# A change to a kernel

A Trainium2 kernel in raw Bass. Each change is traced through the code before it is run; then its result is given, and at the end why.

## The inputs

The reference program's inputs, by name, type and shape:

~~~text
x: float32 [4, 512, 512]
ctx_2048: float32 [4, 512, 512]
mask_1x1xSxS2_fc1: float32 [1, 1, 512, 512]
mask_Bx1xSxS2_ff1: float32 [4, 1, 512, 512]
L0_xattn_ln1_s: float32 [512]
L0_xattn_ln1_b: float32 [512]
L0_xattn_w_qkv: float32 [512, 1536]
L0_xattn_b_qkv: float32 [1536]
L0_xattn_w_ao: float32 [512, 512]
L0_xattn_b_ao: float32 [512]
L0_xattn_ln2_s: float32 [512]
L0_xattn_ln2_b: float32 [512]
L0_xattn_w_q: float32 [512, 512]
L0_xattn_b_q: float32 [512]
L0_xattn_w_kv: float32 [512, 1024]
L0_xattn_b_kv: float32 [1024]
L0_xattn_w_co: float32 [512, 512]
L0_xattn_b_co: float32 [512]
L0_xattn_ln3_s: float32 [512]
L0_xattn_ln3_b: float32 [512]
L0_xattn_w1: float32 [512, 2048]
L0_xattn_b1: float32 [2048]
L0_xattn_w2: float32 [2048, 512]
L0_xattn_b2: float32 [512]
L1_xattn_w_q: float32 [512, 512]
L1_xattn_w_k: float32 [512, 512]
L1_xattn_w_v: float32 [512, 512]
L1_xattn_w_o: float32 [512, 512]
L1_xattn_alpha: float32 []
~~~

## The kernel

This version passes the check below. Parts that the changes do not touch are left out, as marked.

~~~python
from contextlib import ExitStack
import concourse.bass as bass
from concourse import mybir
F32 = mybir.dt.float32
F32R = mybir.dt.float32r
ALU = mybir.AluOpType
ACT = mybir.ActivationFunctionType
P = 128
B, S, H = 4, 512, 512
NH, HD = 16, 32
T = S // P
C = H // P
FF = 4 * H
M = FF // P
GH = P // HD
G = NH // GH
TILES = NH * T
EPS = 1e-5
HI, LO = 0, 1
PASSES = ((HI, HI), (LO, HI), (HI, LO))
def wait(eng, sem, value):
    if not isinstance(value, int) or value > 0:
        eng.wait_ge(sem, value)
def hold(dve, sem, value, cell):
    wait(dve, sem, value)
    dve.memset(cell, 0.0)
# ... lines 27 to 30 left out
class Place:
    def __init__(self, nc, ctx, phase):
        self.nc, self.ctx, self.phase, self.sems = nc, ctx, phase, []
    def sb(self, name, shape, dt=F32):
        return self.ctx.enter_context(self.nc.sbuf_tensor(f"{self.phase}_{name}", shape, dt))
    def sem(self, name):
        self.sems.append(self.ctx.enter_context(self.nc.semaphore(f"{self.phase}_{name}")))
        return self.sems[-1]
# ... lines 39 to 46 left out
def tiles(x, b):
    return x[b, :, :].rearrange("(t p) n -> p t n", p=P)
def row(v, n):
    return v.rearrange("(a n) -> a n", a=1).broadcast_to([P, n])
def project_phase(nc, name, ps, ident, x, norm, transposed, natural, scratch):
    blocks = [w for w, _, _ in transposed] + [w for w, _ in natural]
    nb, nt = len(blocks), len(transposed)
    outs = nb * G
    with ExitStack() as ctx, ExitStack() as work:
        pl = Place(nc, ctx, name)
        staged = pl.sb("staged", [P, nb, C, H])
        w = pl.sb("w", [P, nb, 2, C, H], F32R)
        xt = pl.sb("xt", [P, T, H])
        xh = pl.sb("xh", [P, T, H]) if norm else xt
# ... lines 61 to 65 left out
        held = pl.sb("held", [P, 1])
# ... lines 67 to 70 left out
        bcol = pl.sb("bcol", [P, max(nt, 1), G])
# ... lines 72 to 88 left out
        stored = [pl.sem(f"stored{i}") for i in range(4)]
        turn_bank = lambda n: ps[:, n % 2, :]
        made_bank = lambda n: ps[:, 4 + n % 4, :]
        block = work.enter_context(nc.Block())
        @block.sync
        def _(sp):
# ... lines 95 to 99 left out
            sp.dma_start(xt[:], tiles(x, 0)).then_inc(x_in, 16)
            for to, src in loads:
                sp.dma_start(to, src).then_inc(w_in, 16)
            def step(b):
                if not isinstance(b, int):
# ... lines 105 to 108 left out
                    sp.dma_start(xt[:], tiles(x, b)).then_inc(x_in, 16)
                for n in range(outs):
                    wait(sp, ready, b * outs + n + 1)
                    blk, g = divmod(n, G)
                    if blk < nt:
                        to = scratch["heads"][transposed[blk][2], b, g, :, :, :]
                        sp.dma_start(to.rearrange("k p n -> p k n"), out[:, n % 4].bitcast(F32))\
                          .then_inc(stored[n % 4], 16)
                    else:
                        sp.dma_start(scratch["v"][b, :, g, :], out[:, n % 4, 0, :].bitcast(F32))\
                          .then_inc(stored[n % 4], 16)
            over_batch(sp, step)
            for s in stored:
                sp.wait_ge(s, 16 * B * outs // 4)
        @block.scalar
        def _(act):
            n_in = 16 * (nb + nt + len(natural) + (2 if norm else 0))
            act.wait_ge(w_in, n_in)
            for i in range(nb):
                act.activation(w[:, i, HI], staged[:, i], ACT.Copy).then_inc(w_hi, 1)
            act.wait_ge(eps_set, 1)
            def step(b):
# ... lines 131 to 133 left out
                for c in range(C):
# ... lines 135 to 140 left out
                    else:
                        act.activation(full[:, c % 2], turn_bank(c), ACT.Copy).then_inc(full_done, 1)
                for n in range(nt * G):
                    blk, g = divmod(n, G)
                    use = b * (outs // 4) + n // 4
                    wait(act, stored[n % 4], 16 * use)
                    act.wait_ge(made, b * outs + n + 1)
                    act.activation(out[:, n % 4, HI], made_bank(n), ACT.Identity, bias=bcol[:, blk, g:g + 1])\
# ... lines 149 to 151 left out
        def _(dve):
            dve.memset(eps[:], EPS).then_inc(eps_set, 1)
            dve.wait_ge(w_in, 16 * (nb + nt + len(natural) + (2 if norm else 0)))
            for i in range(nb):
                dve.wait_ge(w_hi, i + 1)
                dve.tensor_tensor(w[:, i, LO], staged[:, i], w[:, i, HI].bitcast(F32), ALU.subtract)\
                   .then_inc(w_lo, 1)
            def step(b):
                dve.wait_ge(x_in, 16 * b + 16)
                if norm:
                    done = b * (2 * T + 1)
                    for t in range(T):
                        dve.bn_stats(stats[:, t, :], xt[:, t, :]).then_inc(stat, 1)
                    hold(dve, stat, done + T, held[:, 0:1])
# ... lines 166 to 171 left out
                    for t in range(T):
                        dve.tensor_scalar(xh[:, t, :], xt[:, t, :], mv[:, t, 0:1], rstd[:, t:t + 1],
                                          ALU.subtract, ALU.mult).then_inc(normed, 1)
                wait(dve, made, b * outs)
                for c in range(C):
                    n = b * C + c
                    dve.wait_ge(full_done, n + 1)
                    dve.tensor_copy(xT[:, HI, c], full[:, c % 2]).then_inc(hi_done, 1)
                    dve.wait_ge(hi_done, n + 1)
                    dve.tensor_tensor(xT[:, LO, c], full[:, c % 2], xT[:, HI, c].bitcast(F32), ALU.subtract)\
                       .then_inc(cut, 1)
                for n in range(outs):
                    blk, g = divmod(n, G)
                    use = b * (outs // 4) + n // 4
                    if blk < nt:
                        dve.wait_ge(rounded, b * nt * G + n + 1)
                        dve.scalar_tensor_tensor(out[:, n % 4, LO], made_bank(n), bcol[:, blk, g:g + 1],
                                                 out[:, n % 4, HI].bitcast(F32), ALU.add, ALU.subtract)\
                           .then_inc(ready, 1)
                    else:
                        wait(dve, stored[n % 4], 16 * use)
                        dve.wait_ge(made, b * outs + n + 1)
                        dve.tensor_tensor(out[:, n % 4, 0].bitcast(F32), made_bank(n), brow[:], ALU.add)\
                           .then_inc(ready, 1)
            over_batch(dve, step)
        @block.tensor
        def _(pe):
            def step(b):
                for c in range(C):
                    n = b * C + c
                    wait(pe, full_done, n - 1)
                    if c == 0:
                        if norm:
                            pe.wait_ge(normed, b * T + T)
                        else:
                            pe.wait_ge(x_in, 16 * b + 16)
                    for t in range(T):
                        mm = pe.transpose(turn_bank(c)[:, t * P:(t + 1) * P], xh[:, t, c * P:(c + 1) * P], ident[:])
                    mm.then_inc(turned, 1)
                pe.wait_ge(cut, b * C + C)
                pe.wait_ge(w_lo, nb)
                for n in range(outs):
                    blk, g = divmod(n, G)
                    wait(pe, ready, b * outs + n - 3)
                    k = 0
                    for c in range(C):
                        for a, m in PASSES:
                            part = slice(g * P, (g + 1) * P)
                            if blk < nt:
                                lhsT, rhs = w[:, blk, a, c, part], xT[:, m, c, :]
                            else:
                                lhsT, rhs = xT[:, a, c, part], w[:, blk, m, c, :]
                            mm = pe.matmul(made_bank(n), lhsT, rhs, start=(k == 0), stop=(k == 3 * C - 1))
                            k += 1
                    mm.then_inc(made, 1)
            over_batch(pe, step)
        work.close()
        pl.clear_sems()
def attention_phase(nc, name, ps, ident, scratch, q_slot, k_slot, mask, w_o, b_o, x, x_out):
    per_seq_mask = mask.shape[0] == B
    SLOTS = 8
    RING = 8
    BANKS = 3
    ADD_LAG = 1
    LAG = 4
    TAKE_LAG = LAG - 1
    with ExitStack() as ctx, ExitStack() as work:
        pl = Place(nc, ctx, name)
        qs = pl.sb("qs", [3 * HD, SLOTS, S], F32R)
        ks = pl.sb("ks", [3 * HD, SLOTS, S], F32R)
        v = pl.sb("v", [P, T, H])
        msk = pl.sb("msk", [P, T, S])
        away = pl.sb("away", [P, T, S])
        tile = pl.sb("tile", [P, RING, S])
        least = pl.sb("least", [P, RING])
        held = pl.sb("held", [P, 2])
        rowsum = pl.sb("rowsum", [P, 2, GH, T])
        inv = pl.sb("inv", [P, GH, T])
        spread = pl.sb("spread", [P, T, GH, HD])
        ones = pl.sb("ones", [P, GH, HD])
        scale = pl.sb("scale", [P, S])
        pT = pl.sb("pT", [P, 2, GH, T, S])
        cn = pl.sb("cn", [P, S])
        cT = pl.sb("cT", [P, 2, G, S], F32R)
        w = pl.sb("w", [P, 2, C, H], F32R)
        xt = pl.sb("xt", [P, T, H])
        brow = pl.sb("brow", [P, H])
        xo = pl.sb("xo", [P, 2, H])
        staged = pT[:, 0, :, 0, :]
# ... lines 261 to 267 stand in the diff
        added = pl.sem("added")
        probs = pl.sem("probs")
        turned = pl.sem("turned")
        taken = pl.sem("taken")
        ones_set = pl.sem("ones_set")
        inv_done = pl.sem("inv_done")
        spread_done = pl.sem("spread_done")
        scale_turned = pl.sem("scale_turned")
        scale_done = pl.sem("scale_done")
        ctx_made = pl.sem("ctx_made")
        ctx_done = pl.sem("ctx_done")
        ctx_hi, ctx_lo = pl.sem("ctx_hi"), pl.sem("ctx_lo")
        with_bias = pl.sem("with_bias")
        out_made = pl.sem("out_made")
        out_ready = pl.sem("out_ready")
        stored = [pl.sem(f"stored{i}") for i in range(2)]
# ... lines 284 to 290 stand in the diff
        def over_sequences(eng, step, late):
            step(0, None)
            with eng.Fori(1, B) as b:
# ... lines 294 to 319 stand in the diff
                    q, k = (scratch["heads"][n, b, g, :, mine, :] for n in (q_slot, k_slot))
                    sp.dma_start(qs[0:2 * HD, s].bitcast(F32), q)\
                      .then_inc(head_in[s], 16)
                    sp.dma_start(qs[2 * HD:3 * HD, s].bitcast(F32), q[HI]).then_inc(head_in[s], 16)
                    sp.dma_start(ks[0:HD, s].bitcast(F32), k[HI]).then_inc(head_in[s], 16)
                    sp.dma_start(ks[HD:3 * HD, s].bitcast(F32), k).then_inc(head_in[s], 16)
# ... lines 326 to 334 stand in the diff
            for s in stored:
                sp.wait_ge(s, 16 * B * T // 2)
        @block.gpsimd
        def _(pool):
            def spread_group(b, g):
                wait(pool, inv_done, b * G + g + 1)
                wait(pool, scale_turned, b * G + g)
                for t in range(T):
                    pool.tensor_tensor(spread[:, t], inv[:, :, t:t + 1].broadcast_to([P, GH, HD]), ones[:],
                                       ALU.mult).then_inc(spread_done, 1)
            def rest_of_group(b, g):
                wait(pool, ctx_hi, b * G + g + 1)
                pool.tensor_tensor(cT[:, LO, g], cn[:], cT[:, HI, g].bitcast(F32), ALU.subtract).then_inc(ctx_lo, 1)
            def late(b, i):
                if i == 4:
                    spread_group(b, G - 1)
                if i == 8:
                    rest_of_group(b, G - 1)
            def step(b, before):
                if before is not None:
                    late(before, 4)
                    late(before, 8)
                for g in range(G - 1):
                    spread_group(b, g)
                    rest_of_group(b, g)
                wait(pool, x_in, 16 * b + 16)
                for t in range(T):
                    pool.tensor_tensor(xt[:, t, :], xt[:, t, :], brow[:], ALU.add).then_inc(with_bias, 1)
            pool.memset(ones[:], 1.0).then_inc(ones_set, 1)
            pool.wait_ge(ones_set, 1)
            pool.wait_ge(w_in, 32)
            over_sequences(pool, step, late)
# ... lines 367 to 381 stand in the diff
                if n % (GH * T) == 0:
                    wait(act, ctx_made, b * G + g - 1)
                act.wait_ge(turned, b * TILES + n + 1)
                act.activation(pT[:, g % 2, j, :, t * P:(t + 1) * P],
                               turn_bank(n).rearrange("p (k q) -> p k q", k=T), ACT.Copy).then_inc(taken, 1)
            def late(b, i):
                if i < TAKE_LAG:
                    take(b, TILES - TAKE_LAG + i)
                if i < GH * T:
                    end_group(b, G - 1, i)
            def step(b, before):
                for i in range(TILES):
                    h, t = divmod(i, T)
                    g, j = divmod(h, GH)
                    if t == 0 and j == 0:
                        wait(act, inv_done, b * G + g - 1)
                    act.wait_ge(added, b * TILES + i + 1)
                    act.activation(tile[:, i % RING], tile[:, i % RING], ACT.Exp, scale=-1.0,
                                   bias=least[:, i % RING:i % RING + 1],
                                   accum_out=rowsum[:, g % 2, j, t:t + 1]).then_inc(probs, 1)
                    if before is not None:
                        late(before, i)
                    if i >= TAKE_LAG:
# ... lines 405 to 410 stand in the diff
            over_sequences(act, step, late)
        @block.vector
        def _(dve):
            def add(b, n):
                t = n % T
                dve.tensor_tensor_reduce(out=tile[:, n % RING], in0=tile[:, n % RING], in1=away[:, t, :],
# ... lines 417 to 427 stand in the diff
                    dve.tensor_tensor(cn[:], ctx_bank, scale[:], ALU.mult).then_inc(ctx_done, 1)
            def out_tile(b, t):
# ... lines 430 to 464 stand in the diff
                    if i >= GH * T:
                        end_group(b, i // (GH * T) - 1, i % (GH * T))
            dve.wait_ge(w_hi, 1)
            dve.tensor_tensor(w[:, LO], staged, w[:, HI].bitcast(F32), ALU.subtract).then_inc(w_lo, 1)
            step(0, None)
            with dve.Fori(1, B) as b:
                step(b, b - 1)
            last_adds(B - 1)
            for i in range(TILES):
                late(B - 1, i)
        @block.tensor
        def _(pe):
            def turn(b, n):
                wait(pe, taken, b * TILES + last_user(n) + 1)
                wait(pe, probs, b * TILES + n + 1)
                for k in range(T):
# ... lines 481 to 524 stand in the diff
                    s = h % SLOTS
                    if t == 0:
                        use = b * (NH // SLOTS) + h // SLOTS + 1
                        pe.wait_ge(head_in[s], 64 * use)
                    wait(pe, masked, b * TILES + last_user(i) + 1)
                    pe.matmul(score_bank(i), qs[:, s, t * P:(t + 1) * P], ks[:, s, :], start=True, stop=True)\
                      .then_inc(scores, 1)
                    if before is not None:
                        late(before, i)
                    if i >= LAG:
                        turn(b, i - LAG)
                    if i >= GH * T:
                        end_group(b, i // (GH * T) - 1, i % (GH * T))
            over_sequences(pe, step, late)
        work.close()
        pl.clear_sems()
def mlp_phase(nc, name, ps, ident, x, norm, w1, b1, w2, b2, x_out):
    with ExitStack() as ctx, ExitStack() as work:
        pl = Place(nc, ctx, name)
        w1s = pl.sb("w1s", [P, 2, C, FF], F32R)
        w2s = pl.sb("w2s", [P, 2, M, H], F32R)
        staged = pl.sb("staged", [P, 2, FF])
        xt = pl.sb("xt", [P, T, H])
        stats = pl.sb("stats", [P, T, 6])
        mv = pl.sb("mv", [P, T, 2])
        std = pl.sb("std", [P, T])
        rstd = pl.sb("rstd", [P, T])
        eps = pl.sb("eps", [P, 1])
        held = pl.sb("held", [P, 1])
        ln_s = pl.sb("ln_s", [P, C])
        ln_b = pl.sb("ln_b", [P, C])
        b1c = pl.sb("b1c", [P, M])
        brow = pl.sb("brow", [P, H])
        xT = pl.sb("xT", [P, 2, C, S], F32R)
        gel = pl.sb("gel", [P, 2, S])
        hT = pl.sb("hT", [P, 2, 2, S], F32R)
        xo = pl.sb("xo", [P, 2, H])
        xh = staged[:, 0].rearrange("p (t n) -> p t n", t=T)
        full = staged[:, 1, 0:2 * S].rearrange("p (a n) -> p a n", a=2)
        par_in = pl.sem("par_in")
        staged_in = [pl.sem(f"staged_in{i}") for i in range(2)]
        w_hi, w_lo = pl.sem("w_hi"), pl.sem("w_lo")
        x_in, eps_set, stat, std_done = (pl.sem(n) for n in ("x_in", "eps_set", "stat", "std_done"))
        normed, turned, full_done, hi_done, cut = (pl.sem(n) for n in ("normed", "turned", "full_done", "hi_done", "cut"))
        hid_made = pl.sem("hid_made")
        gel_done = pl.sem("gel_done")
        gel_hi = pl.sem("gel_hi")
        gel_cut = pl.sem("gel_cut")
        hid_used = pl.sem("hid_used")
        with_bias = pl.sem("with_bias")
        out_ready = pl.sem("out_ready")
        stored = [pl.sem(f"stored{i}") for i in range(2)]
        turn_bank = lambda n: ps[:, n % 2, :]
        hid_bank = lambda n: ps[:, 2 + n % 2, :]
        out_bank = lambda t: ps[:, 4 + t, :]
        PIECES = 2 * C
        w1_piece = lambda n, part: w1s[:, part, n, :]
        w2_piece = lambda n, part: w2s[:, part, (n - C) * T:(n - C + 1) * T, :].rearrange("p m n -> p (m n)")
        piece = lambda n, part: w1_piece(n, part) if n < C else w2_piece(n, part)
        block = work.enter_context(nc.Block())
        @block.sync
        def _(sp):
            for n in range(PIECES):
                wait(sp, w_lo, n - 1)
                if n < C:
                    src = w1[n * P:(n + 1) * P, :]
                    to = staged[:, n % 2]
                else:
                    src = w2[(n - C) * FF // C:(n - C + 1) * FF // C, :].rearrange("(m p) n -> p m n", p=P)
                    to = staged[:, n % 2].rearrange("p (m n) -> p m n", n=H)
                sp.dma_start(to, src).then_inc(staged_in[n % 2], 16)
                if n == 0:
                    for to, src in ((ln_s[:], norm[0]), (ln_b[:], norm[1]),
                                    (b1c[:], b1), (brow[:], row(b2, H))):
                        sp.dma_start(to, src).then_inc(par_in, 16)
            def step(b):
                wait(sp, out_ready, b * T)
                sp.dma_start(xt[:], tiles(x, b)).then_inc(x_in, 16)
                for t in range(T):
                    sp.wait_ge(out_ready, b * T + t + 1)
                    sp.dma_start(x_out[b, t * P:(t + 1) * P, :], xo[:, t % 2, :]).then_inc(stored[t % 2], 16)
            over_batch(sp, step)
            for s in stored:
                sp.wait_ge(s, 16 * B * T // 2)
        @block.gpsimd
        def _(pool):
            def step(b):
                pool.wait_ge(normed, b * T + T)
                for t in range(T):
                    pool.tensor_tensor(xt[:, t, :], xt[:, t, :], brow[:], ALU.add).then_inc(with_bias, 1)
# ... lines 615 to 617 left out
        def _(act):
            act.wait_ge(par_in, 64)
            act.wait_ge(eps_set, 1)
            for n in range(PIECES):
                act.wait_ge(staged_in[n % 2], 16 * (n // 2 + 1))
                act.activation(piece(n, HI), staged[:, n % 2], ACT.Copy).then_inc(w_hi, 1)
# ... lines 624 to 641 left out
        def _(dve):
            dve.memset(eps[:], EPS).then_inc(eps_set, 1)
            for n in range(PIECES):
                dve.wait_ge(w_hi, n + 1)
                dve.tensor_tensor(piece(n, LO), staged[:, n % 2], piece(n, HI).bitcast(F32), ALU.subtract)\
                   .then_inc(w_lo, 1)
            dve.wait_ge(w_lo, PIECES)
            def step(b):
                done = b * (2 * T + 1)
                dve.wait_ge(x_in, 16 * b + 16)
                for t in range(T):
                    dve.bn_stats(stats[:, t, :], xt[:, t, :]).then_inc(stat, 1)
                hold(dve, stat, done + T, held[:, 0:1])
# ... lines 655 to 660 left out
                for t in range(T):
                    dve.tensor_scalar(xh[:, t, :], xt[:, t, :], mv[:, t, 0:1], rstd[:, t:t + 1],
                                      ALU.subtract, ALU.mult).then_inc(normed, 1)
                wait(dve, hid_made, b * M)
                for c in range(C):
                    n = b * C + c
                    dve.wait_ge(full_done, n + 1)
                    dve.tensor_copy(xT[:, HI, c], full[:, c % 2]).then_inc(hi_done, 1)
                    dve.wait_ge(hi_done, n + 1)
                    dve.tensor_tensor(xT[:, LO, c], full[:, c % 2], xT[:, HI, c].bitcast(F32), ALU.subtract)\
                       .then_inc(cut, 1)
                for m in range(M):
# ... lines 673 to 675 left out
                    dve.tensor_copy(hT[:, m % 2, HI], gel[:, m % 2]).then_inc(gel_hi, 1)
                    dve.wait_ge(gel_hi, n + 1)
                    dve.tensor_tensor(hT[:, m % 2, LO], gel[:, m % 2], hT[:, m % 2, HI].bitcast(F32), ALU.subtract)\
# ... lines 679 to 681 left out
                for t in range(T):
                    wait(dve, stored[t % 2], 16 * (b * (T // 2) + t // 2))
                    dve.tensor_tensor(xo[:, t % 2], out_bank(t), xt[:, t, :], ALU.add).then_inc(out_ready, 1)
            over_batch(dve, step)
        @block.tensor
        def _(pe):
            pe.wait_ge(w_lo, PIECES)
            def step(b):
                pe.wait_ge(normed, b * T + T)
                for c in range(C):
                    wait(pe, full_done, b * C + c - 1)
                    for t in range(T):
                        mm = pe.transpose(turn_bank(c)[:, t * P:(t + 1) * P], xh[:, t, c * P:(c + 1) * P], ident[:])
                    mm.then_inc(turned, 1)
                pe.wait_ge(cut, b * C + C)
                for m in range(M + 2):
                    if m < M:
                        wait(pe, gel_done, b * M + m - 1)
                        n = 0
                        for c in range(C):
                            for a, r in PASSES:
                                mm = pe.matmul(hid_bank(m), w1s[:, a, c, m * P:(m + 1) * P], xT[:, r, c, :],
                                               start=(n == 0), stop=(n == 3 * C - 1))
                                n += 1
                        mm.then_inc(hid_made, 1)
                    k = m - 2
                    if k >= 0:
                        if k == 0:
                            wait(pe, out_ready, b * T)
                        pe.wait_ge(gel_cut, b * M + k + 1)
                        for t in range(T):
                            for n, (a, r) in enumerate(PASSES):
                                mm = pe.matmul(out_bank(t), hT[:, k % 2, a, t * P:(t + 1) * P], w2s[:, r, k, :],
                                               start=(k == 0 and n == 0), stop=(k == M - 1 and n == 2))
                        mm.then_inc(hid_used, 1)
# ... lines 717 to 719 left out
def last_phase(nc, name, ps, ident, x, enc, w_q, w_k, w_v, w_o, alpha, x_out):
    with ExitStack() as ctx, ExitStack() as work:
        pl = Place(nc, ctx, name)
# ... lines 723 to 727 left out
        xt = pl.sb("xt", [P, 2, T, H])
# ... lines 729 to 736 left out
        pT = pl.sb("pT", [P, 2, 2, T, P], F32R)
        xo = pl.sb("xo", [P, 2, H])
# ... lines 739 to 755 left out
        out_ready = pl.sem("out_ready")
        stored = [pl.sem(f"stored{i}") for i in range(2)]
        N_PRE = 3 * C
        bank2 = lambda n: ps[:, n % 2, :]
        bank4 = lambda n: ps[:, 4 + n % 4, :]
        score_bank = lambda t: ps[:, 2 + t % 2, :]
        block = work.enter_context(nc.Block())
        @block.sync
        def _(sp):
# ... lines 765 to 767 left out
            def step(b):
                wait(sp, turned, b * 2 * C)
                sp.dma_start(xt[:, 1], tiles(enc, b)).then_inc(e_in, 16)
                wait(sp, out_ready, b * T)
                sp.dma_start(xt[:, 0], tiles(x, b)).then_inc(x_in, 16)
                for t in range(T):
                    sp.wait_ge(out_ready, b * T + t + 1)
                    sp.dma_start(x_out[b, t * P:(t + 1) * P, :], xo[:, t % 2, :]).then_inc(stored[t % 2], 16)
            over_batch(sp, step)
            for s in stored:
                sp.wait_ge(s, 16 * B * T // 2)
        @block.scalar
        def _(act):
            for n in range(N_PRE):
                i, c = divmod(n, C)
                act.wait_ge(pre_made, n + 1)
                to = woT[:, c, :] if i == 0 else (kq, vo)[i - 1][:, HI, c, :]
                act.activation(to, bank4(n), ACT.Copy).then_inc(pre_hi, 1)
            def step(b):
                for n in range(2 * C):
# ... lines 788 to 790 left out
                    act.activation(xT[:, 1 - n // C, HI, n % C], bank2(n), ACT.Copy).then_inc(turn_hi, 1)
                for n in range(2 * C):
# ... lines 793 to 795 left out
                    to = gT[:, HI, n, :] if n < C else u[:, HI, n - C, :]
                    act.activation(to, bank4(n), ACT.Copy).then_inc(made_hi, 1)
# ... lines 798 to 803 left out
                for t in range(T):
                    wait(act, delta, b * T + t - 1)
                    act.wait_ge(p_turned, b * T + t + 1)
                    act.activation(pT[:, t % 2, HI].rearrange("p k q -> p (k q)"), bank2(t), ACT.Copy)\
# ... lines 808 to 810 left out
        def _(dve):
            dve.wait_ge(w_in, 80)
            for n in range(C, N_PRE):
# ... lines 814 to 816 left out
                dve.tensor_tensor(w[:, LO, c, :], bank4(n), w[:, HI, c, :].bitcast(F32), ALU.subtract)\
                   .then_inc(pre_done, 1)
            def step(b):
                for n in range(2 * C):
                    which = 1 - n // C
                    dve.wait_ge(turn_hi, b * 2 * C + n + 1)
                    dve.tensor_tensor(xT[:, which, LO, n % C], bank2(n), xT[:, which, HI, n % C].bitcast(F32),
                                      ALU.subtract).then_inc(cut, 1)
                for n in range(2 * C):
                    dve.wait_ge(made_hi, b * 2 * C + n + 1)
                    to = gT[:, :, n, :] if n < C else u[:, :, n - C, :]
                    dve.tensor_tensor(to[:, LO], bank4(n), to[:, HI].bitcast(F32), ALU.subtract).then_inc(made_cut, 1)
                for t in range(T):
                    dve.wait_ge(scores, b * T + t + 1)
                    wait(dve, p_turned, b * T)
                    dve.tensor_scalar(sc[:, t], score_bank(t), -float(H) ** -0.5, None, ALU.mult, ALU.min,
# ... lines 833 to 836 left out
                dve.tensor_scalar(by[:], inv[:], al[:, 0:1], None, ALU.mult).then_inc(by_done, 1)
                for t in range(T + 1):
                    if t < T:
                        dve.wait_ge(p_hi, b * T + t + 1)
                        dve.tensor_tensor(pT[:, t % 2, LO].rearrange("p k q -> p (k q)"), bank2(t),
                                          pT[:, t % 2, HI].rearrange("p k q -> p (k q)").bitcast(F32),
# ... lines 843 to 845 left out
                    else:
                        k = t - 1
                        wait(dve, stored[k % 2], 16 * (b * (T // 2) + k // 2))
                        dve.wait_ge(delta, b * T + k + 1)
                        dve.scalar_tensor_tensor(xo[:, k % 2], bank4(k), by[:, k:k + 1], xt[:, 0, k, :],
                                                 ALU.mult, ALU.add).then_inc(out_ready, 1)
            over_batch(dve, step)
        @block.tensor
        def _(pe):
            pe.wait_ge(w_in, 80)
            for n in range(N_PRE):
# ... lines 857 to 859 left out
                elif n >= 4:
                    pe.wait_ge(pre_hi, n - 3)
                if i == 0:
                    for k in range(C):
                        mm = pe.transpose(bank4(n)[:, k * P:(k + 1) * P], ws[:, 3, k, c * P:(c + 1) * P], ident[:])
                else:
                    if i == 2 and c == 0:
                        pe.wait_ge(pre_hi, C)
                    for k in range(C):
# ... lines 869 to 872 left out
                        mm = pe.matmul(bank4(n), lhsT, rhs, start=(k == 0), stop=(k == C - 1))
                mm.then_inc(pre_made, 1)
            pe.wait_ge(pre_done, 2 * C)
            def product(bank, stationary, moving):
                n = 0
                for c in range(C):
                    for a, r in PASSES:
                        mm = pe.matmul(bank, stationary(a, c), moving(r, c), start=(n == 0), stop=(n == 3 * C - 1))
                        n += 1
                return mm
            def step(b):
                for n in range(2 * C):
# ... lines 885 to 891 left out
                    for t in range(T):
                        mm = pe.transpose(bank2(n)[:, t * P:(t + 1) * P], xt[:, which, t, c * P:(c + 1) * P], ident[:])
                    mm.then_inc(turned, 1)
                pe.wait_ge(cut, b * 2 * C + 2 * C)
                for n in range(2 * C):
                    wait(pe, made_cut, b * 2 * C + n - 3)
                    wait(pe, out_ready, b * T)
                    part = slice((n % C) * P, (n % C + 1) * P)
                    if n < C:
                        mm = product(bank4(n), lambda a, c: kq[:, a, c, part], lambda r, c: xT[:, 1, r, c, :])
                    else:
                        mm = product(bank4(n), lambda a, c: xT[:, 1, a, c, part], lambda r, c: vo[:, r, c, :])
                    mm.then_inc(made, 1)
# ... lines 905 to 911 left out
                def turn(t):
                    pe.wait_ge(probs, b * T + t + 1)
                    wait(pe, p_cut, b * T + t - 1)
                    for k in range(T):
                        mm = pe.transpose(bank2(t)[:, k * P:(k + 1) * P], sc[:, t, k * P:(k + 1) * P], ident[:])
                    mm.then_inc(p_turned, 1)
                turn(0)
                for t in range(T):
# ... lines 920 to 922 left out
                    product(bank4(t), lambda a, c: pT[:, t % 2, a, c, :], lambda r, c: u[:, r, c, :]).then_inc(delta, 1)
            over_batch(pe, step)
def layer_and_cross_attention_kernel(nc, a, out):
    with ExitStack() as ctx:
        scratch = {
            "heads": nc.dram_tensor("heads", [4, B, G, 2, P, S], F32, kind="Internal").ap(),
# ... lines 929 to 937 left out
        ps = ctx.enter_context(nc.psum_tensor("ps", [P, 8, S], F32))
        ident = ctx.enter_context(nc.sbuf_tensor("ident", [P, P], F32))
# ... lines 940 to 955 left out
        project_phase(nc, "self_qkv", ps, ident, a["x"], (a["columns_L0_xattn_ln1_s"], a["columns_L0_xattn_ln1_b"]),
                      [(cut(wqkv, 0), col(cqkv, 0), 0), (cut(wqkv, 1), col(cqkv, 1), 1)],
                      [(cut(wqkv, 2), vec(bqkv, 2))], scratch)
        project_phase(nc, "cross_kv", ps, ident, a["ctx_2048"], None,
                      [(cut(wkv, 0), col(ckv, 0), 3)], [(cut(wkv, 1), vec(bkv, 1))], cross)
        attention_phase(nc, "self_att", ps, ident, scratch, 0, 1, a["mask_1x1xSxS2_fc1"], a["L0_xattn_w_ao"],
                        a["L0_xattn_b_ao"], a["x"], x1)
        project_phase(nc, "cross_q", ps, ident, x1, (a["columns_L0_xattn_ln2_s"], a["columns_L0_xattn_ln2_b"]),
                      [(a["L0_xattn_w_q"], a["columns_L0_xattn_b_q"], 2)], [], cross)
        attention_phase(nc, "cross_att", ps, ident, cross, 2, 3, a["mask_Bx1xSxS2_ff1"], a["L0_xattn_w_co"],
                        a["L0_xattn_b_co"], x1, x2)
        mlp_phase(nc, "mlp", ps, ident, x2, (a["columns_L0_xattn_ln3_s"], a["columns_L0_xattn_ln3_b"]), a["L0_xattn_w1"],
                  a["columns_L0_xattn_b1"], a["L0_xattn_w2"], a["L0_xattn_b2"], x3)
        last_phase(nc, "last", ps, ident, x3, a["ctx_2048"], a["L1_xattn_w_q"], a["L1_xattn_w_k"],
# ... lines 970 to 994 left out
~~~

## The check

Each version is built for the chip and then run in the instruction-level simulator with its race detector on. The run must end, and the outputs must be finite and agree with the reference within bounds. A version can fail by a data race, a semaphore race, a deadlock, NaN or inf, wrong values, a read of memory that it has not written, or a refusal by the build. The simulator fills memory that was never written with NaN and refuses most reads of bytes that still belong to an earlier tile.

## Change 1, to the kernel above

~~~diff
--- before.py
+++ after.py
@@ -261,7 +261,7 @@
         w_in, w_hi, w_lo = pl.sem("w_in"), pl.sem("w_hi"), pl.sem("w_lo")
         head_in = [pl.sem(f"head_in{i}") for i in range(SLOTS)]
         v_in, x_in = pl.sem("v_in"), pl.sem("x_in")
-        mask_in = pl.sem("mask_in")
+        mask_in = [pl.sem(f"mask_in{t}") for t in range(T)]
         away_done = pl.sem("away_done")
         scores = pl.sem("scores")
         masked = pl.sem("masked")
@@ -284,7 +284,8 @@
         score_bank = lambda i: ps[:, i % BANKS, :]
         turn_bank = lambda i: ps[:, BANKS + i % BANKS, :]
         ctx_bank = ps[:, 6, :]
-        out_bank = scale_bank = ps[:, 7, :]
+        scale_bank = ps[:, 7, :]
+        out_bank = lambda t: ps[:, 7 - t % 2, :]
         def last_user(i):
             return i - BANKS if i >= BANKS else max(k for k in range(-BANKS, 0) if (k + TILES) % BANKS == i)
         block = work.enter_context(nc.Block())
@@ -294,26 +295,38 @@
                 step(b, b - 1)
             for i in range(TILES):
                 late(B - 1, i)
-        PV_AT = LAG + 3
-        OUT_AT = (14, 18, 22, 29)
+        INV_AT = 3
+        PV_AT = 6
+        SCALE_AT = 8
+        CTX_AT = 10
+        CUT_AT = 10
+        CUT0_AT = 34
+        OUT_AT = (16, 19, 26, 30)
+        OUT_STEPS = 3
+        OUT_TAKE_AT = (18, 21, 29, 33)
+        STORE_AT = (12, 12, 14, 15)
         @block.sync
         def _(sp):
             sp.dma_start(staged, chunks(w_o)).then_inc(w_in, 16)
             sp.dma_start(brow[:], row(b_o, H)).then_inc(w_in, 16)
             if not per_seq_mask:
-                sp.dma_start(msk[:], tiles(mask[:, 0], 0)).then_inc(mask_in, 16)
-            def store(b):
-                for t in range(T):
-                    wait(sp, out_ready, b * T + t + 1)
-                    sp.dma_start(x_out[b, t * P:(t + 1) * P, :], xo[:, t % 2, :]).then_inc(stored[t % 2], 16)
-            def late(b, i):
-                if i == 32:
-                    store(b)
+                for t in range(T):
+                    sp.dma_start(msk[:, t], mask[0, 0, t * P:(t + 1) * P, :]).then_inc(mask_in[t], 16)
+            def late(b, h):
+                for t in range(T):
+                    if h == STORE_AT[t]:
+                        wait(sp, out_ready, b * T + t + 1)
+                        sp.dma_start(x_out[b, t * P:(t + 1) * P, :], xo[:, t % 2, :]).then_inc(stored[t % 2], 16)
+            def load_mask(b):
+                for t in range(T):
+                    wait(sp, masked, b * TILES - T + t + 1)
+                    sp.dma_start(msk[:, t], mask[b, 0, t * P:(t + 1) * P, :]).then_inc(mask_in[t], 16)
             def step(b, before):
-                if per_seq_mask:
-                    wait(sp, masked, b * TILES)
-                    sp.dma_start(msk[:], tiles(mask[:, 0], b)).then_inc(mask_in, 16)
+                if per_seq_mask and before is None:
+                    load_mask(b)
                 for h in range(NH):
+                    if per_seq_mask and before is not None and h == SLOTS - 1:
+                        load_mask(b)
                     g, j = divmod(h, GH)
                     s, mine = h % SLOTS, slice(j * HD, (j + 1) * HD)
                     wait(sp, scores, b * TILES + (h - SLOTS + 1) * T)
@@ -326,9 +339,9 @@
                     if h == 4:
                         wait(sp, ctx_made, b * G)
                         sp.dma_start(v[:], scratch["v"][b, :, :, :]).then_inc(v_in, 16)
-                    if before is not None and h == 8:
-                        late(before, 32)
-                    if h == 9:
+                    if before is not None:
+                        late(before, h)
+                    if h == NH - 1:
                         wait(sp, out_ready, b * T)
                         sp.dma_start(xt[:], tiles(x, b)).then_inc(x_in, 16)
             over_sequences(sp, step, late)
@@ -367,15 +380,17 @@
         @block.scalar
         def _(act):
             def end_group(b, g, i):
-                if i == 9:
+                if i == SCALE_AT:
                     wait(act, scale_turned, b * G + g + 1)
                     wait(act, ctx_done, b * G + g)
                     act.activation(scale[:], scale_bank, ACT.Copy).then_inc(scale_done, 1)
-                if i == 13:
-                    wait(act, ctx_done, b * G + g + 1)
-                    if g == 0:
-                        wait(act, out_made, b * T)
-                    act.activation(cT[:, HI, g], cn[:], ACT.Copy).then_inc(ctx_hi, 1)
+                if i == CUT_AT and g > 0:
+                    round_ctx(b, g)
+            def round_ctx(b, g):
+                wait(act, ctx_done, b * G + g + 1)
+                if g == 0:
+                    wait(act, out_made, b * T)
+                act.activation(cT[:, HI, g], cn[:], ACT.Copy).then_inc(ctx_hi, 1)
             def take(b, n):
                 h, t = divmod(n, T)
                 g, j = divmod(h, GH)
@@ -405,6 +420,8 @@
                         take(b, i - TAKE_LAG)
                     if g > 0:
                         end_group(b, g - 1, i % (GH * T))
+                    if i == CUT0_AT:
+                        round_ctx(b, 0)
             act.wait_ge(w_in, 32)
             act.activation(w[:, HI], staged, ACT.Copy).then_inc(w_hi, 1)
             act.wait_ge(w_lo, 1)
@@ -417,11 +434,11 @@
                                          scale=1.0, scalar=3.0e38, op0=ALU.add, op1=ALU.min,
                                          accum_out=least[:, n % RING:n % RING + 1]).then_inc(added, 1)
             def end_group(b, g, i):
-                if i == 4:
+                if i == INV_AT:
                     wait(dve, probs, b * TILES + (g + 1) * GH * T)
                     wait(dve, spread_done, (b * G + g) * T)
                     dve.reciprocal(inv[:], rowsum[:, g % 2]).then_inc(inv_done, 1)
-                if i == 12:
+                if i == CTX_AT:
                     wait(dve, scale_done, b * G + g + 1)
                     wait(dve, ctx_made, b * G + g + 1)
                     wait(dve, ctx_lo, b * G + g)
@@ -430,35 +447,35 @@
                 wait(dve, with_bias, b * T + t + 1)
                 wait(dve, stored[t % 2], 16 * (b * (T // 2) + t // 2))
                 wait(dve, out_made, b * T + t + 1)
-                dve.tensor_tensor(xo[:, t % 2], out_bank, xt[:, t, :], ALU.add).then_inc(out_ready, 1)
+                dve.tensor_tensor(xo[:, t % 2], out_bank(t), xt[:, t, :], ALU.add).then_inc(out_ready, 1)
             def late(b, i):
                 if i < GH * T:
                     end_group(b, G - 1, i)
-                if i - 1 in OUT_AT:
-                    out_tile(b, OUT_AT.index(i - 1))
+                if i in OUT_TAKE_AT:
+                    out_tile(b, OUT_TAKE_AT.index(i))
             def last_adds(b):
                 hold(dve, masked, b * TILES + TILES, held[:, 0:1])
                 for n in range(TILES - ADD_LAG, TILES):
                     add(b, n)
-            def make_away(b):
-                wait(dve, added, b * TILES)
-                dve.wait_ge(mask_in, 16 * b + 16)
-                dve.tensor_scalar(away[:], msk[:], -10000.0, 10000.0, ALU.mult, ALU.add).then_inc(away_done, 1)
-                hold(dve, away_done, b + 1, held[:, 1:2])
+            def make_away(b, t):
+                dve.wait_ge(mask_in[t], 16 * b + 16)
+                dve.tensor_scalar(away[:, t, :], msk[:, t, :], -10000.0, 10000.0, ALU.mult, ALU.add)\
+                   .then_inc(away_done, 1)
             def step(b, before):
-                if per_seq_mask or before is None:
-                    if before is not None:
-                        last_adds(before)
-                    make_away(b)
+                new_mask = per_seq_mask or before is None
                 for i in range(TILES):
+                    if new_mask and i < T:
+                        make_away(b, i)
                     wait(dve, turned, b * TILES + i - RING + 1)
                     wait(dve, scores, b * TILES + i + 1)
                     wait(dve, masked, b * TILES + i - ADD_LAG + 1)
+                    if new_mask and ADD_LAG <= i < T + ADD_LAG:
+                        dve.wait_ge(away_done, b * T + i - ADD_LAG + 1)
                     dve.scalar_tensor_tensor(tile[:, i % RING], score_bank(i), -float(HD) ** -0.5, msk[:, i % T, :],
                                              ALU.mult, ALU.mult).then_inc(masked, 1)
                     if i >= ADD_LAG:
                         add(b, i - ADD_LAG)
-                    elif before is not None and not per_seq_mask:
+                    elif before is not None:
                         add(before, TILES + i - ADD_LAG)
                     if before is not None:
                         late(before, i)
@@ -481,44 +498,52 @@
                     mm = pe.transpose(turn_bank(n)[:, k * P:(k + 1) * P], tile[:, n % RING, k * P:(k + 1) * P], ident[:])
                 mm.then_inc(turned, 1)
             def end_group(b, g, i):
-                if i == 8:
+                if i == SCALE_AT:
                     wait(pe, spread_done, (b * G + g + 1) * T)
-                    if g == 0:
-                        wait(pe, out_ready, (b - 1) * T + T - 1)
+                    if g < 2:
+                        wait(pe, out_ready, (b - 1) * T + (1, 3)[g])
                     for t in range(T):
                         mm = pe.transpose(scale_bank[:, t * P:(t + 1) * P],
                                           spread[:, t].rearrange("p j d -> p (j d)"), ident[:])
                     mm.then_inc(scale_turned, 1)
-                if i == PV_AT:
-                    if g == 0:
-                        wait(pe, v_in, 16 * b + 16)
-                    wait(pe, ctx_done, b * G + g)
-                    wait(pe, taken, b * TILES + (g + 1) * GH * T)
-                    for k in range(T):
-                        for j in range(GH):
-                            h = g * GH + j
-                            mm = pe.matmul(ctx_bank[j * HD:(j + 1) * HD, :], v[:, k, h * HD:(h + 1) * HD],
-                                           pT[:, g % 2, j, k, :], start=(k == 0), stop=(k == T - 1))
-                    mm.then_inc(ctx_made, 1)
-            def out_tile(b, t):
-                wait(pe, ctx_lo, b * G + G)
-                next_scale = t == T - 1 and not isinstance(b, int)
-                wait(pe, scale_done, b * G + G + next_scale)
-                wait(pe, out_ready, b * T + t)
-                n = 0
-                for c in range(C):
-                    for a, m in PASSES:
-                        mm = pe.matmul(out_bank, cT[:, a, c, t * P:(t + 1) * P], w[:, m, c, :],
-                                       start=(n == 0), stop=(n == 3 * C - 1))
-                        n += 1
-                mm.then_inc(out_made, 1)
+                if PV_AT <= i < PV_AT + T:
+                    k = i - PV_AT
+                    if k == 0:
+                        if g == 0:
+                            wait(pe, v_in, 16 * b + 16)
+                        wait(pe, ctx_done, b * G + g)
+                        if g < 2:
+                            wait(pe, out_ready, (b - 1) * T + (2, 4)[g])
+                        wait(pe, taken, b * TILES + (g + 1) * GH * T)
+                    for j in range(GH):
+                        h = g * GH + j
+                        mm = pe.matmul(ctx_bank[j * HD:(j + 1) * HD, :], v[:, k, h * HD:(h + 1) * HD],
+                                       pT[:, g % 2, j, k, :], start=(k == 0), stop=(k == T - 1))
+                    if k == T - 1:
+                        mm.then_inc(ctx_made, 1)
+            def out_tile(b, t, piece):
+                if piece == 0:
+                    wait(pe, ctx_lo, b * G + G)
+                    next_group = t >= 2 and not isinstance(b, int)
+                    wait(pe, (scale_done, ctx_done)[t % 2], b * G + G + next_group)
+                    if t >= 2:
+                        wait(pe, out_ready, b * T + t - 1)
+                passes = [(c, a, m) for c in range(C) for a, m in PASSES]
+                count = len(passes) // OUT_STEPS
+                for n in range(piece * count, (piece + 1) * count):
+                    c, a, m = passes[n]
+                    mm = pe.matmul(out_bank(t), cT[:, a, c, t * P:(t + 1) * P], w[:, m, c, :],
+                                   start=(n == 0), stop=(n == len(passes) - 1))
+                if piece == OUT_STEPS - 1:
+                    mm.then_inc(out_made, 1)
             def late(b, i):
                 if i < LAG:
                     turn(b, TILES - LAG + i)
                 if i < GH * T:
                     end_group(b, G - 1, i)
-                if i in OUT_AT:
-                    out_tile(b, OUT_AT.index(i))
+                for t in range(T):
+                    if OUT_AT[t] <= i < OUT_AT[t] + OUT_STEPS:
+                        out_tile(b, t, i - OUT_AT[t])
             def step(b, before):
                 for i in range(TILES):
                     h, t = divmod(i, T)
~~~

### Trace

1. The diff in order.
- `mask_in` becomes T=4 semaphores, one per query tile.
- `out_bank(t)` is `7 - t % 2`: bank 7 (shared with `scale_bank`) for t=0,2 and bank 6 (shared with `ctx_bank`) for t=1,3.
- New step constants.
- SP: mask loads split by tile. With a per-sequence mask and b≥1 they sit at `h == SLOTS - 1`. Stores spread over h=12,12,14,15; `xt` load moved from h=9 to h=15.
- ACT: `SCALE_AT`; `round_ctx`, with group 0 at i=34.
- DVE: reciprocal at 3, context scaling at 10, output takes at 18,21,29,33; `make_away` split by tile, its hold and `added` wait removed, `last_adds` only at the end.
- PE: PV matmuls over i=6..9, output tiles in three pieces, new waits on `out_ready`, `scale_done`, `ctx_done`.

2. Bank 7, in a step for b with late work for b-1.
- Output 0 runs at PE i=16..18 after `scale_done` reaches (b-1)*4+4, so the old scale has been read.
- DVE takes it at i=18. Scale of group 0 at i=24 waits `out_ready` (b-1)*4+1.
- Output 2 at 26 waits `scale_done` for one more group, and `out_ready` for tile 0.
- Scale of group 1 at 40 waits `out_ready` (b-1)*4+3.

Every writer of bank 7 follows its last reader.

3. Bank 6.
- Output 1 at 19..21 waits `ctx_done` (b-1)*4+4.
- PV of group 0 at 22 waits `out_ready` (b-1)*4+2.
- Output 3 at 30..32 waits `ctx_done` for one more group, which DVE gives at i=26.
- PV of group 1 at 38 waits (b-1)*4+4.

Could the split PV lose its sums to matmuls issued between its pieces? The PSUM page of the Trainium skill says `first_mm` clears bits over one bank and the quadrants written. The four j outputs lie in four quadrants, and scores, turns and scale go to banks 0..5 and 7. Closed.

4. `cT` of group 0. `round_ctx(b, 0)` at ACT i=34 waits `out_made` b*T, given by PE at i=32. PE there needs `ctx_done` from DVE i=26, `probs` up to 29 and `masked` up to tile 29. ACT i=34 is behind none of these, so no cycle arises. Pool's `rest_of_group(b,0)` follows, then the spread of group 1. DVE's reciprocal at 35 needs earlier spreads and `probs` b*64+32, given by ACT at i=31, and PE's scale of group 1 is at 40. Closed.

5. Stores and `xo`. DVE's take of tile 2 at i=29 waits `stored[0]` at 16*(2*(b-1)+1). SP sends tiles 0 and 1 at h=12, whose head load waits `scores` b*64+20, met at PE i=19. Tile 3 at DVE i=33 needs `stored[1]`, also from h=12. `xt` at h=15 waits `out_ready` b*T, after the last reader. No fault.

6. Self attention: `mask_1x1...` has leading dimension 1, so by its name `per_seq_mask` is false and all four mask tiles are loaded before the loops. At b=0 `make_away(0, t)` runs at i=0..3, each behind `mask_in[t] >= 16`. `add(b, i-1)` waits `away_done` i first. No new mask work occurs for b≥1. In each later step `add(before, 63)` runs at i=0 through the `elif before is not None` branch, so `probs` reaches the count that the reciprocal at i=3 needs.

7. Cross attention: `mask_Bx1...` has leading dimension 4, so `per_seq_mask` is true. Step 0 calls `load_mask(0)` before the head loop: the thresholds are -3..0, which `wait` skips. Sequence 0 can proceed.

8. Cross attention, b=1, on SP. `load_mask(1)` now stands inside `for h in range(NH)` at `h == SLOTS - 1`, which is h=7. Its own waits, `masked` 61..64, belong to sequence 0 and are met. What does SP wait on before h=7? Heads 0..4 wait `scores` 36, 40, 44, 48, 52, all from sequence 0. Then at h=4 comes `wait(sp, ctx_made, b * G)`, that is `ctx_made >= 4`, ahead of the `v` load. Is the fourth increment available without the new mask?

9. The source of that increment. In PE's `step`, `end_group(b, i // (GH * T) - 1, ...)` covers i=16..63, thus groups 0..2. Group 3 of sequence 0 is made only in `late(0, i)`, inside step 1. With `PV_AT` 6 and T=4, `mm.then_inc(ctx_made, 1)` fires at i=9.

10. PE's path to i=9 in step 1. Each trip first does `wait(pe, masked, b * TILES + last_user(i) + 1)` and issues the score matmul; `late` follows.
- i=0,1,2: `last_user` is -1, -3, -2, giving `masked` 64, 62, 63, met by sequence 0.
- i=3: `last_user` is 0, giving `masked >= 65`, the first tile of sequence 1.
- i=9: `masked >= 71`.

PE therefore cannot pass i=3 until DVE has masked tile 0 of sequence 1.

11. DVE in step 1 at i=0: `new_mask` is true, so `make_away(1, 0)` comes first, with `dve.wait_ge(mask_in[0], 16 * b + 16)`, that is 32. Only `load_mask(0)` has signalled `mask_in[0]`, to 16. The next 16 come from `load_mask(1)`, which SP issues at h=7.

12. The ring closes: SP at h=4 waits for `ctx_made` 4; PE needs `masked` 65 to get beyond i=3 and so to i=9; DVE needs `mask_in[0]` 32; SP gives that only after h=4. Could another path break it? `masked` is incremented only by the scaled-score instruction, which stands after `make_away` in the same DVE stream. `mask_in` gets increments only from the SP loads. `ctx_made` has no other producer. DVE also holds `add(0, 63)` behind that blocked wait, so ACT's last exponent of sequence 0 does not run either. Nothing gets free.

13. The removed `wait(dve, added, b * TILES)`: with it gone, `make_away(b, 0)` for b≥1 would overwrite `away[:, 0]` behind the add of tile 60 with no printed wait naming that add. This access would first occur at b=1 of cross attention, where DVE is blocked ahead of it, so it cannot be met first.

14. Weighing. The bank sharing, the split PV and the store order close by their waits in steps 2 to 5, and self attention runs through. The cycle of step 12 depends on no timing and arises in the second sequence of cross attention, ahead of the possible hazard in step 13. The forecast is a deadlock among SP, PE and DVE.

Verdict before the run: it deadlocks (chance of passing: 3 in 100).

### Result

The version deadlocked.

~~~text
DeadlockException: Deadlock detected!
simulate(): machine quiescent with 11 timeline(s) still parked — deadlock:
  Core 0: SP waits for PE, PE waits for DVE, DVE waits for SP.
  The program has branches, so an instruction said to be still to come may never run.
  Core 0: SP is stuck at I-12563 (FusedRegOps, just before kernel.py:341): cross_att_ctx_made (Sem226) is 3 and must be >= 4. PE I-8806 (Matmult, kernel.py:520) would add 1, but comes 65 instructions after I-8711, where PE is stuck; 4 more instructions would add to it.
  Core 0: PE is stuck at I-8711 (Matmult, kernel.py:555): cross_att_masked (Sem216) is 64 and must be >= 65. DVE I-7502 (TensorScalarPtr, kernel.py:474) would add 1, but comes 4 instructions after I-7492, where DVE is stuck; 63 more instructions would add to it.
  Core 0: DVE is stuck at I-7492 (TensorScalarPtr, kernel.py:462): cross_att_mask_in0 (Sem210) is 16 and must be >= 32. SP I-6094 (DMACopy, kern
~~~

## Trying a fix

Step 12 found this ring: SP is stuck with `cross_att_ctx_made` at 3 of 4, PE with `cross_att_masked` at 64 of 65, and DVE with `cross_att_mask_in0` at 16 of 32; the message is cut in its DVE entry. The mask load must precede the `ctx_made` wait. The missing `added` wait of step 13 is restored per tile.

~~~diff
--- before.py
+++ after.py
@@ -326,5 +326,5 @@
                     load_mask(b)
                 for h in range(NH):
-                    if per_seq_mask and before is not None and h == SLOTS - 1:
+                    if per_seq_mask and before is not None and h == 4:
                         load_mask(b)
                     g, j = divmod(h, GH)
@@ -459,4 +459,5 @@
                     add(b, n)
             def make_away(b, t):
+                wait(dve, added, b * TILES - T + t + 1)
                 dve.wait_ge(mask_in[t], 16 * b + 16)
                 dve.tensor_scalar(away[:, t, :], msk[:, t, :], -10000.0, 10000.0, ALU.mult, ALU.add)\
~~~

At the top of h=4, `load_mask(b)` needs only `masked` counts of the previous sequence, so DVE gets its mask and PE reaches the fourth `ctx_made`. The new `added` wait names the add that last read `away[:, t]`; for t=3 that add is issued at i=0, ahead of `make_away(b, 3)`, so no new ring forms. The remaining risk is a race in later cross-attention sequences, which the deadlock hid; the bank and store orders traced close by their waits. Chance of passing: 88 in 100.

The patched version passed the check.

The run confirms that the ring is gone and that no race shows in later sequences; the patched version was not run on a chip. The message is cut in its DVE entry, where it names SP's instruction I-6094; its SP entry is whole. Moving `load_mask` cures the fault, since an added wait cannot open a ring. It makes the loads of heads 4 to 6 queue behind the last `masked` waits of the previous sequence. Placing the `v` load and its `ctx_made` wait after the mask loads at h=7 is another place to mend. The need of the `added` wait is unproven.

## Why change 1 failed

Each engine's waits stand in its program order, as the code shows, so a load that a wait's producer needs has to be issued ahead of that wait. Before the change, the mask load stood before the head loop and so before the wait ahead of the `v` load. The change put it at h=7, behind that wait at h=4. A chip would hang too, as the Trainium skill's page "Debugging Trainium Hangs" lists an unsatisfiable set of semaphore waits among causes.

The trace in hindsight. The forecast of a deadlock was right. Steps 8 to 12 decided it and hold, and the message gives the same counts.

Step 4 counts `probs` too high: the last piece of output 3 at PE i=32 is issued ahead of `turn(b, 28)`, so it needs only 28 of the current sequence, not 29. The order that the step finds is unchanged. Step 10 is loose in "Each trip first does": where t is 0, `pe.wait_ge(head_in[s], 64 * use)` stands ahead of the `masked` wait. It was met at i=0, since PE stopped later, on `masked`.

Step 13 raised a second doubt: the removed `wait(dve, added, b * TILES)`. The failing run stopped ahead of that access, and the patched version supplies the wait per tile, so neither run shows whether its absence would be reported. The pass leaves steps 2 to 5 unrefuted in the simulator.

To carry over. When a load is moved later in an in-order queue, list every wait that now stands ahead of it, and check whether any of those waits needs work that itself needs the load, directly or through other engines. Check every kind of trip; here the ring first arises where the late work of the previous sequence overlaps.
